# A change to a kernel

A Trainium2 kernel in raw Bass. Each change is traced through the code before it is run; then its result is given, and at the end why.

## The inputs

From the reference program:

~~~python
kernel_name = 'mk_adaln_attn_ffn_d1_seqx_r8_e2ea29'
~~~

The reference program's inputs, by name, type and shape:

~~~text
x: float32 [8, 128, 128]
fside_BxSxS_0: float32 [8, 128, 128]
itok_B_18_1004: int32 [8]
condB_tauraws: float32 [8]
cond_256: float32 [8, 32]
condB_bn2: float32 [8]
cond_1024: float32 [8, 128]
L0_cond_Wq: float32 [128, 128]
L0_cond_bq: float32 [128]
L0_cond_Wk: float32 [128, 128]
L0_cond_bk: float32 [128]
L0_cond_Wv: float32 [128, 128]
L0_cond_bv: float32 [128]
L0_cond_Wo: float32 [128, 128]
L0_cond_bo: float32 [128]
L0_cond_b_prev: float32 [1, 1, 128]
L0_cond_b_self: float32 [1, 1, 128]
L0_attn_wq: float32 [128, 128]
L0_attn_wkv: float32 [256, 128]
L0_attn_wo: float32 [128, 128]
L0_attn_gamma: float32 [128]
L0_attn_beta: float32 [128]
L0_cond2_tau_ctx: float32 []
L0_cond2_Wg: float32 [128, 256]
L0_cond2_bg: float32 [128]
L0_cond2_Wn1: float32 [32, 128]
L0_cond2_bn1: float32 [32]
L0_cond2_Wsoma: float32 [128, 128]
L0_cond2_bsoma: float32 [128]
L0_cond2_Wtemp: float32 [128, 128]
L0_cond2_btemp: float32 [128]
L0_cond2_Wout: float32 [128, 128]
L0_cond2_gamma: float32 [128]
L0_cond2_beta: float32 [128]
L0_ffn_W1: float32 [8, 128, 512]
L0_ffn_b1: float32 [8, 512]
L0_ffn_W2: float32 [8, 512, 128]
L0_ffn_b2: float32 [8, 128]
L0_ffn_Wr: float32 [128, 8]
L0_ffn_br: float32 [8]
~~~

## The kernel

This version passes the check below. Parts that the changes do not touch are left out, as marked.

~~~python
from contextlib import ExitStack
import concourse.bass as bass
from concourse import mybir
ALU = mybir.AluOpType
ACT = mybir.ActivationFunctionType
AX = mybir.AxisListType
F32 = mybir.dt.float32
BF16 = mybir.dt.bfloat16
I32 = mybir.dt.int32
U32 = mybir.dt.uint32
def fused_layer(nc, A, out):
    NB, T, D = A["x"].shape
    H = 16
    DH = D // H
    G = H // 4
    HALF = NB // 2
    HT = HALF * T
    NT = NB * T
    WINDOW = 16
    NE, _, FF = A["L0_ffn_W1"].shape
    FC = FF // 128
    ND = A["cond_1024"].shape[0]
    NH1 = A["cond_256"].shape[1]
    TILES = NT // 128 + NE - 1
    SCALE = float(DH) ** -0.5
    MASKED = -1.0e30
    EPS = 1e-5
    PRODUCTS = ((0, 1, 2, 0, 1, 0), (0, 0, 0, 1, 1, 2))
    NSLOT = len(PRODUCTS[0])
    NPROD = NSLOT * DH
    KROWS = 96
    SPAN = KROWS // DH
    RMASK, RSHIFT = KROWS - 1, KROWS - 3
    ctx = ExitStack()
    with ctx:
        sb = lambda name, shape, dt=F32: ctx.enter_context(nc.sbuf_tensor("t_" + name, shape, dt))
        sem = lambda name: ctx.enter_context(nc.semaphore(name))
        dram = lambda name, shape, dt=F32: nc.dram_tensor(name, shape, dt).ap()
# ... lines 39 to 59 left out
        ROW = 2 * D + 1
        GATE = 2 * D
        rows = sb("rows", [128, NB, ROW])
        x1, z = rows[:, :, 0:D], rows[:, :, D:2 * D]
# ... lines 64 to 72 left out
        RESIDUE_PARTS = 4
        BLOCK_ROWS = slice(1, 1 + 2 * (T // WINDOW), 2)
# ... lines 75 to 85 left out
        P = sb("P", [128, 3, 512])
# ... lines 87 to 101 left out
        mv = sb("mv", [128, NB, 2])
        rstd = sb("rstd", [128, NB])
        zshift = sb("zshift", [128, NB])
        mhalf = sb("mhalf", [128, NB])
        gamma1 = sb("gamma1", [128, D])
# ... lines 107 to 177 left out
        NG = 4
# ... lines 179 to 194 left out
        xb = x_tok
# ... lines 196 to 198 left out
        ps = [ctx.enter_context(nc.psum_tensor(f"ps{i}", [128, 512], F32)) for i in range(8)]
        MAX_BANKS, SCORE_BANKS, VALUE_BANKS = ps[0:2], ps[2:4], ps[4:6]
        AHEAD = 8
        UNITS = G * NB
        GROUPS = (range(0, HALF), range(HALF, NB - 1), range(NB - 1, NB))
        LAG_SCORES, LAG_VALUES = 9, 11
        LAG_PVTR, LAG_OUT = 13, 16
        NEGM_AT = G
        EMA_AT = 3 * G
        QK, VW = 1, 3
        HANDOFF = [half * HALF * G + HALF * G - 1 + LAG_OUT for half in range(2)]
        WINDOW_AT = UNITS + LAG_OUT - 1
        LAG_WVALUES, LAG_WOUT = 2, 5
        TURNS = WINDOW_AT + UNITS + LAG_WOUT
        FRONT_AT = WINDOW_AT + HALF * G - 1 + LAG_WOUT + 6
        HIDDEN_AT = WINDOW_AT + UNITS + 1
        def handoff(t, step):
            return [half for half in range(2) if t == HANDOFF[half] + step]
        order = [("trS2_0", 6), ("trX_0", 7), ("qT_0", 0), ("kT_0", 1), ("trS2_1", 4), ("trX_1", 5), ("qT_1", 2),
# ... lines 218 to 248 left out
        def job_wait_free(eng, name):
            bank, n = job[name]
            if n:
                eng.wait_ge(bank_read[bank], n)
        def job_full(ins, name):
            ins.then_inc(bank_full[job[name][0]], 1)
        def job_wait_full(eng, name):
            eng.wait_ge(bank_full[job[name][0]], job[name][1] + 1)
        def job_read(ins, name):
            ins.then_inc(bank_read[job[name][0]], 1)
        def job_wait_read(eng, name):
            eng.wait_ge(bank_read[job[name][0]], job[name][1] + 1)
# ... lines 261 to 284 left out
        stack_zero = [sem(f"stack_zero{i}") for i in range(2)]
        wdh_ready = sem("wdh_ready")
        rest_ready = sem("rest_ready")
        mid_ready = sem("mid_ready")
        mask_row_ready = sem("mask_row_ready")
        ld_wb, ld_wcr, ld_c, ld_f, ld_brow = sem("ld_wb"), sem("ld_wcr"), sem("ld_c"), sem("ld_f"), sem("ld_brow")
        ld_tau, ld_braw, ld_g1, ld_blend = sem("ld_tau"), sem("ld_braw"), sem("ld_g1"), sem("ld_blend")
        window_scores_full, window_scores_read = sem("window_scores_full"), sem("window_scores_read")
        vpad_clear = sem("vpad_clear")
        shift_ready, z_scaled = sem("shift_ready"), sem("z_scaled")
        stats_ready = sem("stats_ready")
        mv_ready, rstd_ready = sem("mv_ready"), sem("rstd_ready")
        x1_ready, xb_ready = sem("x1_ready"), sem("xb_ready")
        band_ready, residue_in = sem("band_ready"), [sem(f"residue_in{i}") for i in range(2)]
        ema_ready, tau_ready, diff_ready, ema_exp = sem("ema_ready"), sem("tau_ready"), sem("diff_ready"), sem("ema_exp")
        tau_abs, tau_exp = sem("tau_abs"), sem("tau_exp")
        wrg_ready, mean_ready = sem("wrg_ready"), sem("mean_ready")
        blend_exp, blend_ready = sem("blend_exp"), sem("blend_ready")
        gate_sig, gated_ready = sem("gate_sig"), sem("gated_ready")
        mod_sig, mod_ready = sem("mod_sig"), sem("mod_ready")
        blend_vector, blend_used, traces_read = sem("blend_vector"), sem("blend_used"), sem("traces_read")
        gated_soma_ready = sem("gated_soma_ready")
        lgm_sub, gexp_ready, onehot_ready, tmap_ready = sem("lgm_sub"), sem("gexp_ready"), sem("onehot_ready"), sem("tmap_ready")
        b_split, b_out = sem("b_split"), sem("b_out")
        z_zeroed, z_out = sem("z_zeroed"), sem("z_out")
# ... lines 310 to 318 left out
        half_of = lambda b: b // HALF
        whole = lambda which, n: P[:, n, :] if which == 0 and n < 2 else qf[:, which, :]
        tokens_of = lambda batches: slice(batches[0] * T, (batches[-1] + 1) * T)
        pair_head = lambda g, j: 8 * (g // 2) + 2 * j + g % 2
        quad_head = lambda g, j: 4 * j + g
        bc_mid = lambda ap, n: ap.unsqueeze(1).broadcast_to([ap.shape[0], n, ap.shape[1]])
        bc_last = lambda ap, n: ap.unsqueeze(2).broadcast_to([ap.shape[0], ap.shape[1], n])
        block = ctx.enter_context(nc.Block())
        @block.sync
        def _(sp):
            col = lambda a: a.rearrange("(p o) -> p o", o=1)
            def tokens_in(half):
                bs = slice(half * HALF, half * HALF + HALF)
                sp.dma_start(s2_tok[:, bs], A["fside_BxSxS_0"][bs].rearrange("b s c -> s b c")).then_inc(ld_s2[half], 16)
                sp.dma_start(x_tok[:, bs], A["x"][bs].rearrange("b s c -> s b c")).then_inc(ld_x[half], 16)
# ... lines 334 to 343 left out
            def constant_rows(half):
                sp.wait_ge(mask_row_in, 16)
                row = mask_row[:, half * HALF:half * HALF + HALF, :].rearrange("o b t -> o (b t)")
                sp.dma_start(Ks[RMASK:KROWS, half], bc_mid(row, H)).then_inc(rows_in[half], 16)
                sp.dma_start(Qs[RMASK:KROWS, half], bc_mid(ones_row[:, 0:HT], H)).then_inc(rows_in[half], 16)
                sp.dma_start(Ks[RSHIFT:RSHIFT + 1, half], bc_mid(ones_row[:, 0:HT], H)).then_inc(rows_in[half], 16)
            def stack_up(att, half):
                n = 2 * att + half
                for part in range(3):
                    for which, stack in enumerate((Qs, Ks)):
                        sp.wait_ge((high_ready, mid_ready, split_ready)[part], 2 * n + which + 1)
                        for slot in range(NSLOT):
                            if PRODUCTS[which][slot] == part:
                                sp.dma_start(stack[2 * slot:KROWS:SPAN, half], parts[:, half, which, part, :])\
                                    .then_inc(stack_in[half], 16)
                    if n == 0 and part == 0:
                        constant_rows(0)
# ... lines 361 to 375 left out
            sp.dma_start(b_raw, A["L0_ffn_b2"]).then_inc(ld_braw, 16)
            sp.dma_start(gamma1[:], A["L0_attn_gamma"].partition_broadcast(128)).then_inc(ld_g1, 16)
            sp.dma_start(beta1[:], A["L0_attn_beta"].partition_broadcast(128)).then_inc(ld_g1, 16)
            sp.dma_start(wc_raw[:, 0:2, :], A["L0_cond2_Wg"].rearrange("e (a c) -> e a c", a=2)).then_inc(ld_wcr, 16)
# ... lines 380 to 397 left out
            for k in range(2 * RESIDUE_PARTS):
                half, part = divmod(k, RESIDUE_PARTS)
                sp.wait_ge(scores_full, 2 * k + 2)
                hs = slice(part * H // RESIDUE_PARTS, (part + 1) * H // RESIDUE_PARTS)
                for stack, residue in ((Ks_all, key_residue), (Qs_all, query_residue)):
                    sp.dma_start(stack[KROWS:128, half, hs], bc_mid(residue[:], H // RESIDUE_PARTS)).then_inc(residue_in[half], 16)
            for half in range(2):
                sp.wait_ge(scores_full, G * HALF * (half + 1))
                for stack, blocks in ((Ks, key_block), (Qs, query_block)):
                    sp.dma_start(stack[BLOCK_ROWS, half], bc_mid(blocks[:], H)).then_inc(stack_in[half], 16)
                for row in (RMASK, RSHIFT):
                    sp.dma_start(Qs[row:row + 1, half], bc_mid(ones_row[:, HT:2 * HT], H)).then_inc(stack_in[half], 16)
                stack_up(1, half)
            sp.wait_ge(b_out, 16)
            sp.wait_ge(brow_zero, 1)
            sp.dma_start(b_rows[0:3], b_dram).then_inc(ld_brow, 16)
            sp.wait_ge(window_scores_full, G * NB)
            sp.dma_start(W1[:], A["L0_ffn_W1"].rearrange("e d f -> d e f")).then_inc(ld_f, 16)
            sp.dma_start(W2[:], A["L0_ffn_W2"].rearrange("e (k p) d -> p e k d", p=128)).then_inc(ld_f, 16)
            token_rows = z_dram[0:NT].rearrange("(b s) c -> s b c", b=NB)
            for half in range(2):
                bs = slice(half * HALF, half * HALF + HALF)
                sp.wait_ge(x1_ready, half + 1)
                sp.dma_start(token_rows[:, bs, 0:D], x1[:, bs, :]).then_inc(x1_out, 16)
            sp.wait_ge(z_scaled, 2)
            sp.wait_ge(gate_ready, 1)
            for half in range(2):
                bs = slice(half * HALF, half * HALF + HALF)
                sp.dma_start(token_rows[:, bs, D:ROW], rows[:, bs, D:ROW]).then_inc(z_out, 16)
        @block.gpsimd
        def _(pool):
            steps = [0]
            def link(ins):
                steps[0] += 1
                ins.then_inc(pool_step, 1)
                pool.wait_ge(pool_step, steps[0])
            link(pool.memset(ident[:], 1.0))
            def zero_rows(stack, half):
                pool.memset(stack[:, half].bitcast(F32), 0.0).then_inc(stack_zero[half], 1)
# ... lines 437 to 446 left out
            link(pool.tensor_copy(len_f[:], len_i[:]))
            pool.tensor_scalar(mask_rows[:], pos_rows[:], len_f[:, 0:1], MASKED, ALU.is_ge, ALU.mult)\
                .then_inc(mask_row_ready, 1)
            pool.wait_ge(mask_row_ready, 1)
            pool.dma_start(mask_row[:], mask_rows[:]).then_inc(mask_row_in, 16)
            def zero_values(half):
                bs = slice(half * HALF, half * HALF + HALF)
                link(pool.memset(v_pad[:, bs], 0.0))
                link(pool.memset(v_pad[:, bs, 0:H:2, DH:DH + 1], 1.0))
                pool.memset(v_pad[:, bs, 1:H:2, 16 + DH:17 + DH], 1.0).then_inc(vpad_zero, 1)
# ... lines 457 to 488 left out
            pool.wait_ge(b_split, 2)
            pool.tensor_tensor(b_parts[:, 2, :], b_rest[:], b_parts[:, 1, :], ALU.subtract).then_inc(b_split, 1)
            pool.wait_ge(ema_exp, 1)
            pool.affine_select(ema[:], ema[:], pattern=[[0, ND + 1], [1, 128]], compare_op=ALU.is_ge,
# ... lines 493 to 515 left out
            def clear_values(half):
                pool.wait_ge(pv_done, G * HALF * (half + 1))
                bs = slice(half * HALF, half * HALF + HALF)
                for g, (a, z_) in enumerate(((DH, DH + 1), (16, 17 + DH), (0, DH + 1), (16, 16 + DH))):
                    m = pool.memset(v_pad[:, bs, g:H:G, a:z_], 0.0)
                m.then_inc(vpad_clear, 1)
            pool.memset(b_rows[:], 0.0).then_inc(brow_zero, 1)
            clear_values(0)
            clear_values(1)
            pool.wait_ge(ld_g1, 32)
            job_wait_full(pool, "trX_1")
            pool.tensor_tensor(xb[:], x_tok[:], bc_mid(beta1[:], NB), ALU.add).then_inc(xb_ready, 1)
            def inverse_std(norm, batches):
                pool.wait_ge(mv_ready, norm * NB + batches[-1] + 1)
                bs = slice(batches[0], batches[-1] + 1)
                link(pool.tensor_scalar(rstd[:, bs], mv[:, bs, 1], EPS, None, ALU.add))
                pool.tensor_tensor(rstd[:, bs], rstd[:, bs], mhalf[:, bs], ALU.pow).then_inc(rstd_ready, 1)
            inverse_std(0, range(0, HALF))
            inverse_std(0, range(HALF, NB))
            inverse_std(1, GROUPS[0])
            job_wait_read(pool, "tg_2")
            job_wait_read(pool, "soma_1")
            cs = tokens_of(GROUPS[2])
            pool.tensor_tensor(gateT[:, cs], gateT[:, cs], somaT[:, cs], ALU.mult).then_inc(gated_soma_ready, 1)
            inverse_std(1, GROUPS[1])
            inverse_std(1, GROUPS[2])
            def fetch(i):
                pool.indirect_dma_start(out=zs[:, i, :], out_offset=None, in_=z_dram,
                                        in_offset=bass.IndirectOffsetOnAxis(perm[:, i:i + 1], 0)).then_inc(zs_in[i], 16)
            pool.wait_ge(z_zeroed, 16)
            pool.wait_ge(x1_out, 32)
# ... lines 547 to 560 left out
        def _(pe):
            def transposes(name, src, count, wait=None):
                job_wait_free(pe, name)
                for i in range(count):
                    m = pe.transpose(bank_of(name)[:, i * 128:(i + 1) * 128], src(i), ident[:])
                job_full(m, name)
            def dense(name, lhsT, rhs, cols_, start=True):
                job_wait_free(pe, name)
                m = pe.matmul(bank_of(name)[:, 0:cols_], lhsT, rhs, start=True, stop=True)
                job_full(m, name)
            def transpose_inputs(half):
                if half == 0:
                    pe.wait_ge(consts_ready, 1)
                pe.wait_ge(ld_s2[half], 16)
                transposes(f"trS2_{half}", lambda i: s2_tok[:, half * HALF + i, :], 4)
                pe.wait_ge(ld_x[half], 16)
                transposes(f"trX_{half}", lambda i: x_tok[:, half * HALF + i, :], 4)
            def project_q(half):
                cs = slice(half * HT, half * HT + HT)
                pe.wait_ge(s2b_ready, half + 1)
                dense(f"qT_{half}", w_dh[:, 0, :], s2bT[:, cs], HT)
            def project_k(half):
                cs = slice(half * HT, half * HT + HT)
                pe.wait_ge(xb_in_ready, half + 1)
                dense(f"kT_{half}", w_dh[:, 1, :], xbT[:, cs], HT)
            def project_self_k(half):
                dense(f"ks_{half}", w_dh[:, 1, :], s2bT[:, half * HT:half * HT + HT], HT)
            def sum_self(half):
                name = f"self_{half}"
                job_wait_read(pe, f"ks_{half}")
                pe.wait_ge(heads_ready, 1)
                job_wait_free(pe, name)
                for i in range(HALF):
                    m = pe.matmul(bank_of(name)[:, i * H:(i + 1) * H], prodT[:, half, i * T:(i + 1) * T], heads[:],
                                  start=True, stop=True)
                job_full(m, name)
            def four_batches(name, half, src, rhs):
                job_wait_free(pe, name)
                for i in range(HALF):
                    b = half * HALF + i
                    m = pe.matmul(bank_of(name)[:, i * D:(i + 1) * D], src[:, b * T:(b + 1) * T], rhs, start=True, stop=True)
                job_full(m, name)
            def router_job():
                pe.wait_ge(wrg_ready, 1)
                pe.wait_ge(mean_ready, 1)
                job_wait_free(pe, "wR")
                bank = bank_of("wR")
                pe.matmul(bank[:, 0:NE], mean_mat[:], wr_g[:], start=True, stop=True)
                m = pe.matmul(bank[:, NE:2 * NE], gb2[:, 1:2].broadcast_to([128, 128]), wr[:], start=True, stop=True)
                job_full(m, "wR")
            def stacked(stack, b, h):
                return stack[:, half_of(b), h, (b % HALF) * T:(b % HALF + 1) * T]
# ... lines 613 to 627 left out
            def turn_shift(b):
                name = f"negm_{b}"
                pe.wait_ge(negm_ready, b + 1)
                if b == 0:
                    pe.wait_ge(consts_ready, 2)
                job_wait_free(pe, name)
                job_full(pe.matmul(bank_of(name)[0:H, 0:T], negm[:, b, :], identb[:], start=True, stop=True), name)
# ... lines 635 to 662 left out
            def wide(name, lhsT, rhs):
                dense(name, lhsT, rhs, HT)
            def project_window_qk(half):
                job_wait_read(pe, f"attnT_{half * HALF + HALF - 1}")
                job_wait_read(pe, "wF")
                wide(f"bq_{half}", wF[:, 0, :], attnT[:, half * HT:half * HT + HT])
                wide(f"bk_{half}", wF[:, 1, :], attnT[:, half * HT:half * HT + HT])
            def project_window_v(half):
                four_batches(f"bv_{half}", half, attnT, wF[:, 2, :])
            def spread_blend(part):
                name = f"bl_{part}"
                job_wait_free(pe, name)
                for i in range(ND // 2):
                    d = part * (ND // 2) + i
                    m = pe.matmul(bank_of(name)[:, i * D:(i + 1) * D], bl_col[:, d:d + 1].broadcast_to([128, 128]), ident[:],
                                  start=True, stop=True)
                job_full(m, name)
# ... lines 680 to 719 left out
            def project_prev_v(half):
                job_wait_read(pe, f"trX_{half}")
                if half == 0:
                    pe.wait_ge(ld_wv, 16)
                four_batches(f"vp_{half}", half, xT, wqkv[:, 2, :])
            def project_self_v(half):
                job_wait_read(pe, f"trS2_{half}")
                four_batches(f"vs_{half}", half, s2T, wqkv[:, 2, :])
# ... lines 728 to 758 left out
            def window_values(b, g):
                u = b * G + g
                pe.wait_ge(window_scores_read, u + 1)
                if g == 0:
                    job_wait_read(pe, f"bv_{half_of(b)}")
                    pe.wait_ge(pv_read, NB + b - 1)
                for j in range(4):
                    m = pe.matmul(VALUE_BANKS[b % 2][32 * j:32 * j + 32, 0:T], v_pad[:, b, quad_head(g, j), :],
                                  P[:, (UNITS + u) % 3, j * T:(j + 1) * T], start=(g == 0), stop=(g == G - 1))
                m.then_inc(pv_done, 1)
            def window_out(b):
                pe.wait_ge(pv_read, NB + b + 1)
                if b == 0:
                    job_wait_read(pe, "wO")
                name = f"y_{b}"
                job_wait_free(pe, name)
                o = bank_of(name)[:, 0:D]
                pe.matmul(o, attnT[:, b * T:(b + 1) * T], wo[:], start=True, stop=False)
                job_full(pe.matmul(o, pv_sb[:, b % 2, 0:T], woT[:], start=False, stop=True), name)
            def by_batch(name, half, lhsT, rhs, n, batches=None):
                job_wait_free(pe, name)
                for i, b in enumerate(batches or range(half * HALF, half * HALF + HALF)):
                    for k in range(len(lhsT)):
                        m = pe.matmul(bank_of(name)[:, i * n:(i + 1) * n], lhsT[k](b), rhs[k], start=(k == 0),
                                      stop=(k == len(lhsT) - 1))
                job_full(m, name)
            tok = lambda src: lambda b: src[:, b * T:(b + 1) * T]
            def transpose_x1(half):
                pe.wait_ge(x1_ready, half + 1)
                transposes(f"x1T_{half}", lambda i: x1[:, half * HALF + i, :], 4)
            def context(half):
                if half == 0:
                    pe.wait_ge(ema_ready, 1)
                by_batch(f"ctxT_{half}", half, [lambda b: x1[:, b, :]], [ema[:, 0, :]], T)
            def hidden(half):
                if half == 0:
                    job_wait_read(pe, "wC1")
                    job_wait_read(pe, "wC2")
                job_wait_read(pe, f"x1T_{half}")
                name = f"h1_{half}"
                job_wait_free(pe, name)
                job_full(pe.matmul(bank_of(name)[0:NH1, :], wn1T[:], x1T[:, half * HT:half * HT + HT],
                                   start=True, stop=True), name)
            def input_gate(half):
                job_wait_read(pe, f"ctxT_{half}")
                by_batch(f"gate_{half}", half, [tok(x1T), tok(ctxT)], [wC[:, 0, :], wC[:, 1, :]], D)
            def modulation(half):
                job_wait_read(pe, f"h1_{half}")
                by_batch(f"mod_{half}", half, [tok(h1T)], [wn2T[:]], ND)
            def soma(half):
                wide(f"soma_{half}", wC[:, 2, :], x1T[:, half * HT:half * HT + HT])
            def traces(b):
                pe.wait_ge(blend_vector, b + 1)
                if b == 0:
                    pe.wait_ge(window_scores_read, UNITS)
                group = [b in batches for batches in GROUPS].index(True)
                i = b - GROUPS[group][0]
                for d in range(ND):
                    m = pe.matmul(ps[group][:, i * T:(i + 1) * T], Gb[:, b % NG, d, :],
                                  ema[:, 1 + d, :], start=(d == 0), stop=(d == ND - 1))
                m.then_inc(blend_used, 1)
            def gate_of(group):
                pe.wait_ge(traces_read, group + 1)
                cs = tokens_of(GROUPS[group])
                dense(f"tg_{group}", wC[:, 3, :], tempT[:, cs], cs.stop - cs.start)
            def output_of(group):
                pe.wait_ge(gated_soma_ready, group + 1)
                by_batch(f"o_{group}", None, [tok(gateT)], [wC[:, 4, :]], D, GROUPS[group])
# ... lines 827 to 885 left out
            def transpose_output(half):
                job_wait_read(pe, ("o_0", "o_2")[half])
                transposes(f"oT_{half}", lambda i: o_raw[:, half * HALF + i, :], 4)
            def router_logits(half):
                job_wait_read(pe, f"oT_{half}")
                by_batch(f"lg_{half}", half, [tok(oT)], [wr_g[:]], NE)
# ... lines 892 to 903 left out
            W = NB * NE
# ... lines 905 to 954 left out
        def _(act):
            def split_high(name, which, n, bias=None):
                job_wait_full(act, name)
                if n:
                    act.wait_ge(rest_ready, 2 * (n - 1) + which + 1)
                if n >= 2:
                    act.wait_ge(stack_in[n % 2], 16 * 2 * NSLOT)
                bank = bank_of(name)
                add = {} if bias is None else {"bias": bias}
                act.activation(parts[:, n % 2, which, 0, :], bank[:, 0:HT], ACT.Identity, **add).then_inc(high_ready, 1)
                job_read(act.activation(whole(which, n), bank[:, 0:HT], ACT.Identity, **add), name)
            def split_middle(which, n):
                act.wait_ge(rest_ready, 2 * n + which + 1)
                act.copy(parts[:, n % 2, which, 1, :], rest[:, which, :]).then_inc(mid_ready, 1)
# ... lines 969 to 975 left out
            def plain_inputs(half):
                cs = slice(half * HT, half * HT + HT)
                for name, dst, ready in ((f"trS2_{half}", s2T, s2b_ready), (f"trX_{half}", xT, xb_in_ready)):
                    act.wait_ge(ready, half + 1)
                    job_wait_full(act, name)
                    job_read(act.copy(dst[:, cs], bank_of(name)[:, 0:HT]), name)
# ... lines 982 to 988 left out
            def evac_self_v(half):
                name = f"vs_{half}"
                job_wait_full(act, name)
                bs = slice(half * HALF, half * HALF + HALF)
                job_read(act.copy(v_self[:, bs, :].rearrange("p b c -> p (b c)"), bank_of(name)[:, :]), name)
            def evac_prev_v(half):
                name = f"vp_{half}"
                bs = slice(half * HALF, half * HALF + HALF)
                job_wait_full(act, name)
                act.wait_ge(vpad_zero, half + 1)
                src = bank_of(name)[:, :].rearrange("p (b h d) -> p b h d", b=HALF, d=DH)
                for odd in range(2):
                    m = act.copy(v_pad[:, bs, odd:H:2, 16 * odd:16 * odd + DH], src[:, :, odd:H:2, :])
                job_read(m, name)
            def evac_blend(part):
                name = f"bl_{part}"
                job_wait_full(act, name)
                ds = slice(part * (ND // 2), (part + 1) * (ND // 2))
                job_read(act.copy(blend[:, ds, :].rearrange("p d c -> p (d c)"), bank_of(name)[:, :]), name)
# ... lines 1008 to 1041 left out
            def weights_of(u):
                act.wait_ge(scores_full, u + 1)
                if u == 0:
                    job_wait_read(act, "ks_0")
                    job_wait_read(act, "ks_1")
                if u >= 3:
                    act.wait_ge(pv_done, u - 2)
                act.activation(P[:, u % 3, :], SCORE_BANKS[u % 2][:, :], ACT.Exp, scale=SCALE).then_inc(scores_read, 1)
            def shift_row(b):
                name = f"negm_{b}"
                job_wait_full(act, name)
                job_read(act.copy(negmT[:, b, :], bank_of(name)[0:H, 0:T]), name)
                job_wait_read(act, name)
                if b >= 2:
                    act.wait_ge(shift_in[b % 2], 16 * (b // 2))
                act.dma_start(Qs[RSHIFT:RSHIFT + 1, half_of(b), :, (b % HALF) * T:(b % HALF + 1) * T], negmT[:, b, :])\
                    .then_inc(shift_in[b % 2], 16)
            def split_window_high(half):
                if half == 0:
                    job_wait_read(act, "wF")
                split_high(f"bq_{half}", 0, 2 + half, cols[:, BWQ:BWQ + 1])
                split_high(f"bk_{half}", 1, 2 + half, cols[:, BWK:BWK + 1])
            def split_window_middle(half):
                split_middle(0, 2 + half)
                split_middle(1, 2 + half)
            def window_weights(u):
                act.wait_ge(window_scores_full, u + 1)
                act.wait_ge(pv_done, UNITS + u - 2)
                act.activation(P[:, (UNITS + u) % 3, :], ps[u % 4][:, :], ACT.Sigmoid, scale=SCALE).then_inc(window_scores_read, 1)
            def window_pv(b):
                act.wait_ge(pv_done, G * (NB + b + 1))
                if b >= 2:
                    job_wait_full(act, f"y_{b-2}")
                else:
                    job_wait_full(act, f"pvtr_{NB-2+b}")
                act.copy(pv_sb[:, b % 2, 0:T], VALUE_BANKS[b % 2][:, 0:T]).then_inc(pv_read, 1)
            def evac(name, dst, rows=128):
                job_wait_full(act, name)
                job_read(act.copy(dst, bank_of(name)[0:rows, 0:HT]), name)
            cut = lambda buf, half: buf[:, half * HT:half * HT + HT]
            def gelu(name, buf, rows, bias, half):
                job_wait_full(act, name)
                job_read(act.activation(cut(buf, half), bank_of(name)[0:rows, :], ACT.Gelu,
                                        bias=cols[0:rows, bias:bias + 1]), name)
            def gate_sigmoid(half):
                bs = slice(half * HALF, half * HALF + HALF)
                job_wait_read(act, f"gate_{half}")
                act.activation(wgate[:, bs, :], wgate[:, bs, :], ACT.Sigmoid).then_inc(gate_sig, 1)
            def mod_sigmoid(half):
                bs = slice(half * HALF, half * HALF + HALF)
                job_wait_read(act, f"mod_{half}")
                act.activation(mod[:, bs, :], mod[:, bs, :], ACT.Sigmoid).then_inc(mod_sig, 1)
# ... lines 1094 to 1163 left out
            def evac_traces(group):
                act.wait_ge(blend_used, GROUPS[group][-1] + 1)
                cs = tokens_of(GROUPS[group])
                act.copy(tempT[:, cs], ps[group][:, 0:cs.stop - cs.start]).then_inc(traces_read, 1)
            def output_gate(group):
                name = f"tg_{group}"
                cs = tokens_of(GROUPS[group])
                job_wait_full(act, name)
                job_read(act.activation(gateT[:, cs], bank_of(name)[:, 0:cs.stop - cs.start], ACT.Sigmoid,
                                        bias=cols[:, BTEMP:BTEMP + 1]), name)
            def evac_output(group):
                name = f"o_{group}"
                batches = GROUPS[group]
                job_wait_full(act, name)
                job_read(act.copy(o_raw[:, batches[0]:batches[-1] + 1, :].rearrange("p b c -> p (b c)"),
                                  bank_of(name)[:, 0:len(batches) * D]), name)
# ... lines 1180 to 1185 left out
            evac_output(1)
            output_gate(2)
            evac("oT_0", cut(oT, 0))
            evac_output(2)
            def scale_z(half):
                act.wait_ge(shift_ready, half + 1)
                for b in range(half * HALF, half * HALF + HALF):
                    m = act.activation(z[:, b, :], o_raw[:, b, :], ACT.Identity, scale=rstd[:, b:b + 1],
                                       bias=zshift[:, b:b + 1])
                m.then_inc(z_scaled, 1)
            evac("oT_1", cut(oT, 1))
            scale_z(0)
            scale_z(1)
            act.wait_ge(lgm_sub, 1)
            act.activation(gexp[:], gexp[:], ACT.Exp).then_inc(gexp_ready, 1)
            for n in range(TILES):
                act.wait_ge(h_full, n + 1)
                if n >= 2:
                    act.wait_ge(y_full, n - 1)
                for c in range(FC):
                    cs = slice(c * 128, (c + 1) * 128)
                    m = act.activation(hsT[:, n % 2, cs], ps[n % 2][:, cs], ACT.Gelu, bias=b1_tile[:, n % 2, c:c + 1])
                m.then_inc(h_read, 1)
        @block.vector
        def _(dve):
            counts = {}
            def link(ins, s=dve_step):
                counts[id(s)] = counts.get(id(s), 0) + 1
                ins.then_inc(s, 1)
                dve.wait_ge(s, counts[id(s)])
            def link_job(ins, name):
                job_read(ins, name)
                job_wait_read(dve, name)
            def evac_transposes(name, dst):
                job_wait_full(dve, name)
                job_read(dve.tensor_copy(dst, bank_of(name)[:, 0:HT]), name)
            dve.memset(Qs[:, 0].bitcast(F32), 0.0).then_inc(stack_zero[0], 1)
            def biased_input(name, half, dst, bias, ready):
                job_wait_full(dve, f"{name}_{half}")
                dve.tensor_scalar(dst[:, half * HT:half * HT + HT], bank_of(f"{name}_{half}")[:, 0:HT],
                                  cols[:, bias:bias + 1], None, ALU.add).then_inc(ready, 1)
# ... lines 1227 to 1231 left out
            def split_rest(name, which, n):
                dve.wait_ge(high_ready, 2 * n + which + 1)
                job_wait_read(dve, name)
                if n:
                    dve.wait_ge(mid_ready, 2 * (n - 1) + which + 1)
                link(dve.tensor_tensor(rest[:, which, :], whole(which, n), parts[:, n % 2, which, 0, :], ALU.subtract), rest_ready)
            def split_low(which, n):
                dve.wait_ge(mid_ready, 2 * n + which + 1)
                link(dve.tensor_tensor(parts[:, n % 2, which, 2, :], rest[:, which, :], parts[:, n % 2, which, 1, :], ALU.subtract),
                     split_ready)
            def split_both(names, n):
                split_rest(names[0], 0, n)
                split_rest(names[1], 1, n)
                split_low(0, n)
                split_low(1, n)
            def self_product(half):
                name = f"ks_{half}"
                job_wait_full(dve, name)
                job_read(dve.scalar_tensor_tensor(prodT[:, half, :], bank_of(name)[:, 0:HT], cols[:, BK:BK + 1], whole(0, half),
                                                  ALU.add, ALU.mult), name)
            def self_scores(half):
                name = f"self_{half}"
                bs = slice(half * HALF, half * HALF + HALF)
                job_wait_full(dve, name)
                link_job(dve.tensor_copy(s_self[:, bs, :].rearrange("p b h -> p (b h)"), bank_of(name)[:, 0:HALF * H]), name)
# ... lines 1257 to 1269 left out
            def row_max(b, g):
                u = b * G + g
                dve.wait_ge(max_scores_full, u + 1)
                dve.tensor_reduce(mx[:, b, 4 * g:4 * g + 4], MAX_BANKS[u % 2][:, :].rearrange("p (j t) -> p j t", j=4),
                                  AX.X, ALU.max).then_inc(max_scores_read, 1)
            def shift(b):
                dve.wait_ge(max_scores_read, G * (b + 1))
                link(dve.tensor_tensor(mx[:, b, :], mx[:, b, :], s_self[:, b, :], ALU.max))
                link(dve.tensor_scalar(negm[:, b, :], mx[:, b, :], -1.0, None, ALU.mult), negm_ready)
                dve.tensor_tensor(sshift[:, b, :], s_self[:, b, :], negm[:, b, :], ALU.add).then_inc(sshift_ready, 1)
            def normalise(b, step):
                name = f"pvtr_{b}"
                k = b % 2
# ... lines 1283 to 1301 left out
            def small_constants(i):
                if i == 1:
                    job_wait_full(dve, "blT")
                    link(dve.tensor_reduce(bl_one[:], bank_of("blT")[:, 0:ND], AX.X, ALU.max))
                    job_read(dve.tensor_scalar(bl_col[:], bank_of("blT")[:, 0:ND], bl_one[:, 0:1], None, ALU.subtract), "blT")
                if i == 2:
                    dve.wait_ge(tau_exp, 2)
                    link(dve.scalar_tensor_tensor(tau2[:], tau[:], -1.0, tau2[:], ALU.mult, ALU.subtract), tau_ready)
                    dve.wait_ge(blend_exp, 1)
                    link(dve.tensor_reduce(bl_one[:], bl_col[:], AX.X, ALU.add))
                    link(dve.reciprocal(bl_inv[:], bl_one[:]))
                    dve.tensor_scalar(bl_col[:], bl_col[:], bl_inv[:, 0:1], None, ALU.mult).then_inc(blend_ready, 1)
                if i == 6:
                    job_wait_full(dve, "wR")
                    dve.tensor_tensor(br_bc[:], bank_of("wR")[:, NE:2 * NE], br_bc[:], ALU.add)
                    job_read(dve.tensor_tensor(wr_g[:], wr_g[:], bank_of("wR")[:, 0:NE], ALU.subtract), "wR")
                if i == 5:
                    dve.wait_ge(ld_c, 16 * 9)
                    dve.tensor_scalar(wr_g[:], wr[:], gb2[:, 0:1], None, ALU.mult).then_inc(wrg_ready, 1)
            def window_v(half):
                name = f"bv_{half}"
# ... lines 1323 to 1325 left out
                    job_wait_read(dve, "vF")
                bias = bv_bc[:].rearrange("p (h d) -> p h d", d=DH).unsqueeze(1)
                src = bank_of(name)[:, :].rearrange("p (b h d) -> p b h d", b=HALF, d=DH)
                for g in range(G):
                    m = dve.tensor_tensor(v_pad[:, half * HALF:half * HALF + HALF, g:H:G, g * DH:(g + 1) * DH],
                                          src[:, :, g:H:G, :], bias[:, :, g:H:G, :].broadcast_to([128, HALF, H // G, DH]),
                                          ALU.add)
                job_read(m, name)
            def statistics(src, b, n):
                dve.bn_stats(stats[:, b, :], src).then_inc(stats_ready, 1)
                dve.wait_ge(stats_ready, n + 1)
                dve.bn_aggr(mv[:, b, :], stats[:, b, :]).then_inc(mv_ready, 1)
            def norm_half(n, buf, half, gamma, into, addend, done):
                bs = slice(half * HALF, half * HALF + HALF)
                dve.wait_ge(rstd_ready, n + 1)
                for b in range(half * HALF, half * HALF + HALF):
                    m = dve.tensor_scalar(buf[:, b, :], buf[:, b, :], mv[:, b, 0:1], rstd[:, b:b + 1],
                                          ALU.subtract, ALU.mult)
                link(m)
                link(dve.tensor_tensor(buf[:, bs, :], buf[:, bs, :], bc_mid(gamma[:], HALF), ALU.mult))
                link(dve.tensor_tensor(into[:, bs, :], buf[:, bs, :], addend, ALU.add), done)
            def residual(b):
                if b == 0:
                    job_wait_read(dve, "wO")
                name = f"y_{b}"
                job_wait_full(dve, name)
                link_job(dve.tensor_tensor(x1[:, b, :], bank_of(name)[:, 0:D], bo_bc[:], ALU.add), name)
                statistics(x1[:, b, :], b, b)
            def add_norm(half):
                if half == 0:
                    dve.wait_ge(ld_g1, 32)
                    dve.wait_ge(xb_ready, 1)
                norm_half(half, x1, half, gamma1, x1, xb[:, half * HALF:half * HALF + HALF, :], x1_ready)
            def gate_sums(half):
                name = f"gate_{half}"
                bs = slice(half * HALF, half * HALF + HALF)
                job_wait_full(dve, name)
                job_read(dve.tensor_tensor(wgate[:, bs, :], bank_of(name)[:, :].rearrange("p (b c) -> p b c", b=HALF),
                                           bc_mid(bg_bc[:], HALF), ALU.add), name)
            def mod_sums(half):
                bs = slice(half * HALF, half * HALF + HALF)
                name = f"mod_{half}"
                job_wait_full(dve, name)
                job_read(dve.tensor_tensor(mod[:, bs, :], bank_of(name)[:, 0:HALF * ND].rearrange("p (b c) -> p b c", b=HALF),
                                           bc_mid(bn2_bc[:], HALF), ALU.add), name)
            def gated_inputs(half):
                bs = slice(half * HALF, half * HALF + HALF)
                dve.wait_ge(gate_sig, half + 1)
                dve.tensor_tensor(wgate[:, bs, :], wgate[:, bs, :], x1[:, bs, :], ALU.mult).then_inc(gated_ready, 1)
            def modulate(half):
                bs = slice(half * HALF, half * HALF + HALF)
                dve.wait_ge(mod_sig, half + 1)
                dve.tensor_scalar(mod[:, bs, :], mod[:, bs, :], 0.5, None, ALU.add).then_inc(mod_ready, 1)
            def blended(b):
                if b % HALF == 0:
                    dve.wait_ge(gated_ready, half_of(b) + 1)
                    dve.wait_ge(mod_ready, half_of(b) + 1)
                if b >= NG:
                    dve.wait_ge(blend_used, b - NG + 1)
                for d in range(ND):
                    m = dve.scalar_tensor_tensor(Gb[:, b % NG, d, :], wgate[:, b, :], mod[:, b, d:d + 1],
                                                 blend[:, d, :], ALU.mult, ALU.mult)
                m.then_inc(blend_vector, 1)
            def gated_soma(group):
                cs = tokens_of(GROUPS[group])
                job_wait_read(dve, f"tg_{group}")
                job_wait_read(dve, f"soma_{half_of(GROUPS[group][0])}")
                dve.tensor_tensor(gateT[:, cs], gateT[:, cs], somaT[:, cs], ALU.mult).then_inc(gated_soma_ready, 1)
            for t in range(TURNS + 1):
                if t < UNITS:
                    row_max(t // G, t % G)
                    if t % G == G - 1 and t >= G:
                        shift(t // G)
                if t == 1:
# ... lines 1400 to 1412 left out
                for half in handoff(t, VW + 1):
                    window_v(half)
                for step in range(3):
                    u = t - LAG_PVTR - step
                    if 0 <= u < UNITS and u % G == G - 1:
                        normalise(u // G, step)
                if t == WINDOW_AT + LAG_WVALUES + UNITS:
                    dve.wait_ge(pv_done, G * 2 * NB)
                    dve.wait_ge(pv_read, 2 * NB - 1)
                    job_wait_full(dve, f"y_{NB-3}")
                    dve.tensor_copy(pv_sb[:, (NB - 1) % 2, 0:T], VALUE_BANKS[(NB - 1) % 2][:, 0:T]).then_inc(pv_read, 1)
                u = t - WINDOW_AT - LAG_WOUT - 1
                if 0 <= u < UNITS and u % G == G - 1:
                    residual(u // G)
                    if u // G == HALF - 1:
                        add_norm(0)
                if t == FRONT_AT + 3:
                    dve.wait_ge(ld_c, 16 * 9)
                    gate_sums(0)
                if t == FRONT_AT + 5:
                    gated_inputs(0)
            mod_sums(0)
            modulate(0)
            add_norm(1)
            job_wait_read(dve, "bl_0")
            job_wait_read(dve, "bl_1")
            for b in range(NB):
                blended(b)
                if b == 3:
                    gate_sums(1)
                    mod_sums(1)
                    modulate(1)
                    gated_inputs(1)
                if b == HALF + 2:
                    gated_soma(0)
            def statistics_z(group):
                job_wait_read(dve, f"o_{group}")
                for b in GROUPS[group]:
                    statistics(o_raw[:, b, :], b, NB + b)
            statistics_z(0)
            gated_soma(1)
            statistics_z(1)
            statistics_z(2)
            for half in range(2):
                name = f"lg_{half}"
                bs = slice(half * HALF, half * HALF + HALF)
                dve.wait_ge(rstd_ready, (3, 5)[half])
                dve.scalar_tensor_tensor(zshift[:, bs], mv[:, bs, 0], -1.0, rstd[:, bs], ALU.mult, ALU.mult)\
                    .then_inc(shift_ready, 1)
                job_wait_full(dve, name)
                link_job(dve.tensor_tensor(lg[:, bs, :], bank_of(name)[:, 0:HALF * NE].rearrange("p (b c) -> p b c", b=HALF),
                                           bc_last(rstd[:, bs], NE), ALU.mult), name)
            link(dve.tensor_tensor(lg[:], lg[:], bc_mid(br_bc[:], NB), ALU.add))
            dve.wait_ge(rank_consts, 1)
            link(dve.tensor_reduce(lgm[:], lg[:], AX.X, ALU.max))
            dve.tensor_tensor(gexp[:], lg[:], bc_last(lgm[:], NE), ALU.subtract).then_inc(lgm_sub, 1)
            link(dve.tensor_tensor(cand[:], lg[:], bc_last(lgm[:], NE), ALU.is_equal))
            link(dve.tensor_tensor(cand[:], cand[:], bc_mid(em8[:], NB), ALU.mult))
            link(dve.tensor_reduce(emin[:], cand[:], AX.X, ALU.min))
            onehot = onehotb[:, NB:]
# ... lines 1473 to 1478 left out
            W = NB * NE
            link(dve.tensor_tensor(cmp[:], bc_last(bank[:, W:W + NE], NB), bc_mid(k128[:], NE), ALU.is_gt))
            link(dve.tensor_reduce(tiles_e[:], cmp[:], AX.X, ALU.add))
            link(dve.tensor_tensor(cmp[:], tri8[:], bc_mid(tiles_e[:], NE), ALU.mult))
            link(dve.tensor_reduce(excl[:], cmp[:], AX.X, ALU.add))
            link_job(dve.scalar_tensor_tensor(cand[:], bc_mid(excl[:], NB), 128.0,
                                              bank[:, 0:W].rearrange("p (b e) -> p b e", e=NE), ALU.mult, ALU.add), "rank")
            link(dve.tensor_tensor(cand[:], cand[:], onehot, ALU.mult))
            link(dve.tensor_reduce(slotf[:], cand[:], AX.X, ALU.add))
            dve.wait_ge(token_no, 1)
            link(dve.tensor_tensor(reached[:], bc_last(slotf[:], TILES + 1), bc_mid(tile_starts[:], NB), ALU.is_ge))
            dve.tensor_tensor(in_tile[:], reached[:, :, 0:TILES], reached[:, :, 1:TILES + 1], ALU.subtract)
            link(dve.tensor_reduce(tile_f[:], reached[:], AX.X, ALU.add))
            dve.tensor_scalar(token_in[:, :, 0, :], in_tile[:], token_col[:, 0:1], None, ALU.mult)
            link(dve.scalar_tensor_tensor(place[:], tile_f[:], -128.0, slotf[:], ALU.mult, ALU.add))
            dve.tensor_tensor(token_in[:, :, 1, :], in_tile[:], bc_last(batch_base[:], TILES), ALU.mult)
            dve.tensor_tensor(place_hot[:], bc_last(place[:], 128), bc_mid(places[:], NB), ALU.is_equal)\
                .then_inc(place_ready, 1)
            link(dve.tensor_tensor(incl[:], excl[:], tiles_e[:], ALU.add))
# ... lines 1498 to 1505 left out
            for i in range(TILES + 2):
                if i < TILES:
# ... lines 1508 to 1514 left out
                    dve.tensor_scalar(zsT[:, i % 2, :], ps[4 + i % 2][:, 0:128], gb2[:, 0:1], gb2[:, 1:2],
                                      ALU.mult, ALU.add).then_inc(zT_read, 1)
                if i >= 2:
                    n = i - 2
                    dve.wait_ge(y_full, n + 1)
                    dve.scalar_tensor_tensor(ys[:, n, :], ps[6 + n % 2][:, 0:D], zs[:, n, GATE:GATE + 1],
                                             zs[:, n, 0:D], ALU.mult, ALU.add).then_inc(y_read, 1)
_OUTS = [((8, 128, 128), "float32")]
def kernel(**inputs):
# ... lines 1524 to 1529 left out
    for name, a in inputs.items():
# ... lines 1531 to 1534 left out
        args[name] = nc.dram_tensor(f"in_{name}_dram", a.shape, _mybir.dt.from_np(a.dtype), kind="ExternalInput").ap()
    shape, dtype = _OUTS[0]
    o = nc.dram_tensor("out_0_dram", shape, _mybir.dt.from_np(_np.dtype(dtype)), kind="ExternalOutput").ap()
# ... lines 1538 to 1541 left out
~~~

## The check

Each version is built for the chip and then run in the instruction-level simulator with its race detector on. The run must end, and the outputs must be finite and agree with the reference within bounds. A version can fail by a data race, a semaphore race, a deadlock, NaN or inf, wrong values, a read of memory that it has not written, or a refusal by the build. The simulator fills memory that was never written with NaN and refuses most reads of bytes that still belong to an earlier tile.

## Change 1, to the kernel above

~~~diff
--- before.py
+++ after.py
@@ -294,7 +294,7 @@
         shift_ready, z_scaled = sem("shift_ready"), sem("z_scaled")
         stats_ready = sem("stats_ready")
         mv_ready, rstd_ready = sem("mv_ready"), sem("rstd_ready")
-        x1_ready, xb_ready = sem("x1_ready"), sem("xb_ready")
+        x1_ready, x1_scaled, xb_ready = sem("x1_ready"), sem("x1_scaled"), sem("xb_ready")
         band_ready, residue_in = sem("band_ready"), [sem(f"residue_in{i}") for i in range(2)]
         ema_ready, tau_ready, diff_ready, ema_exp = sem("ema_ready"), sem("tau_ready"), sem("diff_ready"), sem("ema_exp")
         tau_abs, tau_exp = sem("tau_abs"), sem("tau_exp")
@@ -417,7 +417,7 @@
             token_rows = z_dram[0:NT].rearrange("(b s) c -> s b c", b=NB)
             for half in range(2):
                 bs = slice(half * HALF, half * HALF + HALF)
-                sp.wait_ge(x1_ready, half + 1)
+                sp.wait_ge(x1_ready, HALF * (half + 1))
                 sp.dma_start(token_rows[:, bs, 0:D], x1[:, bs, :]).then_inc(x1_out, 16)
             sp.wait_ge(z_scaled, 2)
             sp.wait_ge(gate_ready, 1)
@@ -530,8 +530,6 @@
                 bs = slice(batches[0], batches[-1] + 1)
                 link(pool.tensor_scalar(rstd[:, bs], mv[:, bs, 1], EPS, None, ALU.add))
                 pool.tensor_tensor(rstd[:, bs], rstd[:, bs], mhalf[:, bs], ALU.pow).then_inc(rstd_ready, 1)
-            inverse_std(0, range(0, HALF))
-            inverse_std(0, range(HALF, NB))
             inverse_std(1, GROUPS[0])
             job_wait_read(pool, "tg_2")
             job_wait_read(pool, "soma_1")
@@ -784,7 +782,7 @@
                 job_full(m, name)
             tok = lambda src: lambda b: src[:, b * T:(b + 1) * T]
             def transpose_x1(half):
-                pe.wait_ge(x1_ready, half + 1)
+                pe.wait_ge(x1_ready, HALF * (half + 1))
                 transposes(f"x1T_{half}", lambda i: x1[:, half * HALF + i, :], 4)
             def context(half):
                 if half == 0:
@@ -1195,9 +1193,9 @@
                 m.then_inc(z_scaled, 1)
             evac("oT_1", cut(oT, 1))
             scale_z(0)
-            scale_z(1)
             act.wait_ge(lgm_sub, 1)
             act.activation(gexp[:], gexp[:], ACT.Exp).then_inc(gexp_ready, 1)
+            scale_z(1)
             for n in range(TILES):
                 act.wait_ge(h_full, n + 1)
                 if n >= 2:
@@ -1335,15 +1333,6 @@
                 dve.bn_stats(stats[:, b, :], src).then_inc(stats_ready, 1)
                 dve.wait_ge(stats_ready, n + 1)
                 dve.bn_aggr(mv[:, b, :], stats[:, b, :]).then_inc(mv_ready, 1)
-            def norm_half(n, buf, half, gamma, into, addend, done):
-                bs = slice(half * HALF, half * HALF + HALF)
-                dve.wait_ge(rstd_ready, n + 1)
-                for b in range(half * HALF, half * HALF + HALF):
-                    m = dve.tensor_scalar(buf[:, b, :], buf[:, b, :], mv[:, b, 0:1], rstd[:, b:b + 1],
-                                          ALU.subtract, ALU.mult)
-                link(m)
-                link(dve.tensor_tensor(buf[:, bs, :], buf[:, bs, :], bc_mid(gamma[:], HALF), ALU.mult))
-                link(dve.tensor_tensor(into[:, bs, :], buf[:, bs, :], addend, ALU.add), done)
             def residual(b):
                 if b == 0:
                     job_wait_read(dve, "wO")
@@ -1351,11 +1340,19 @@
                 job_wait_full(dve, name)
                 link_job(dve.tensor_tensor(x1[:, b, :], bank_of(name)[:, 0:D], bo_bc[:], ALU.add), name)
                 statistics(x1[:, b, :], b, b)
-            def add_norm(half):
-                if half == 0:
+            def add_norm(b, step):
+                if b == 0 and step == 0:
                     dve.wait_ge(ld_g1, 32)
                     dve.wait_ge(xb_ready, 1)
-                norm_half(half, x1, half, gamma1, x1, xb[:, half * HALF:half * HALF + HALF, :], x1_ready)
+                if step == 0:
+                    dve.wait_ge(mv_ready, b + 1)
+                    dve.scalar_tensor_tensor(x1[:, b, :], x1[:, b, :], mv[:, b, 0:1], gamma1[:], ALU.subtract, ALU.mult)\
+                        .then_inc(x1_scaled, 1)
+                if step == 1:
+                    dve.wait_ge(x1_scaled, b + 1)
+                    dve.wait_ge(rstd_ready, b + 1)
+                    dve.scalar_tensor_tensor(x1[:, b, :], x1[:, b, :], rstd[:, b:b + 1], xb[:, b, :], ALU.mult, ALU.add)\
+                        .then_inc(x1_ready, 1)
             def gate_sums(half):
                 name = f"gate_{half}"
                 bs = slice(half * HALF, half * HALF + HALF)
@@ -1371,6 +1368,7 @@
             def gated_inputs(half):
                 bs = slice(half * HALF, half * HALF + HALF)
                 dve.wait_ge(gate_sig, half + 1)
+                dve.wait_ge(x1_ready, HALF * (half + 1))
                 dve.tensor_tensor(wgate[:, bs, :], wgate[:, bs, :], x1[:, bs, :], ALU.mult).then_inc(gated_ready, 1)
             def modulate(half):
                 bs = slice(half * HALF, half * HALF + HALF)
@@ -1424,8 +1422,10 @@
                 u = t - WINDOW_AT - LAG_WOUT - 1
                 if 0 <= u < UNITS and u % G == G - 1:
                     residual(u // G)
-                    if u // G == HALF - 1:
-                        add_norm(0)
+                    add_norm(u // G, 0)
+                u = t - WINDOW_AT - LAG_WOUT - 3
+                if 0 <= u < UNITS and u % G == G - 1:
+                    add_norm(u // G, 1)
                 if t == FRONT_AT + 3:
                     dve.wait_ge(ld_c, 16 * 9)
                     gate_sums(0)
@@ -1433,7 +1433,8 @@
                     gated_inputs(0)
             mod_sums(0)
             modulate(0)
-            add_norm(1)
+            add_norm(NB - 1, 1)
+            dve.wait_ge(x1_ready, NB)
             job_wait_read(dve, "bl_0")
             job_wait_read(dve, "bl_1")
             for b in range(NB):
@@ -1456,7 +1457,7 @@
             for half in range(2):
                 name = f"lg_{half}"
                 bs = slice(half * HALF, half * HALF + HALF)
-                dve.wait_ge(rstd_ready, (3, 5)[half])
+                dve.wait_ge(rstd_ready, (NB + 1, NB + 3)[half])
                 dve.scalar_tensor_tensor(zshift[:, bs], mv[:, bs, 0], -1.0, rstd[:, bs], ALU.mult, ALU.mult)\
                     .then_inc(shift_ready, 1)
                 job_wait_full(dve, name)
~~~

### Trace

1. Hunks in order.
   - Semaphore line: adds `x1_scaled`.
   - sync: the `x1_out` stores wait `x1_ready >= HALF * (half + 1)`, that is 4 and 8, formerly 1 and 2.
   - gpsimd: both `inverse_std(0, ...)` calls go. They wrote `rstd` and incremented `rstd_ready`.
   - tensor: `transpose_x1` waits 4 and 8 on `x1_ready`.
   - scalar: `scale_z(1)` moves behind the `gexp` exponential.
   - vector: `norm_half` goes. `add_norm(b, step)` works per batch on `x1`, `mv`, `gamma1`, `rstd`, `xb`. `gated_inputs` gains an `x1_ready` wait.
   - vector loop: step 0 runs right after `residual`, step 1 two turns later. The last batch's step 1 runs after the loop, followed by a wait for `x1_ready >= NB`.
   - vector tail: the `zshift` waits become `rstd_ready` (9, 11), formerly (3, 5).

2. Constants: `_OUTS` gives eight batches of 128 tokens and D = 128, so NB = 8, HALF = 4, T = 128, DH = 8, G = 4, UNITS = 32. GROUPS are batches 0-3, 4-6 and 7. With W = WINDOW_AT, TURNS = W + 32 + 5 and the loop's last t is W + 37.

3. Is the new step 0 legal and ordered? `scalar_tensor_tensor(x1[:, b, :], x1[:, b, :], mv[:, b, 0:1], gamma1[:], ALU.subtract, ALU.mult)` has two SBUF tensor inputs, both starting at partition 0, and a fp32 [128,1] pointer scalar. The Trainium skill's quadrant hazard concerns two SBUF inputs that start in different quadrants, which is not the case here. `residual(b)` ends with `link_job`, which waits for the x1 write. `bn_stats` reads x1, and `dve.wait_ge(stats_ready, n + 1)` proves that read finished before x1 is overwritten. `dve.wait_ge(mv_ready, b + 1)` covers the `mv` read, and `ld_g1 >= 32` covers gamma. Step 0 closes.

4. Is step 1 legal and scheduled for every batch? It computes (x1 * rstd) + xb, with in-place output; `x1_scaled >= b + 1` orders it after step 0. Turn arithmetic: u = t - W - 8, so batch 0 (u = 3) runs at t = W + 11, batch 3 (u = 15) at W + 23, batch 6 (u = 27) at W + 35. Batch 7 would need u = 31, t = W + 39, beyond the last turn W + 37; `add_norm(NB - 1, 1)` after the loop supplies it. Its step 0 runs with the residual at u = t - W - 6 = 31, t = W + 37, inside the loop. Each batch gets both steps exactly once, so `x1_ready` could reach 8.

5. Arithmetic order: ((x1 - mean) * gamma) * rstd + xb, against the old ((x1 - mean) * rstd) * gamma + xb. `rstd` is per partition and gamma per column, so the products agree but for rounding.

6. Do the x1 consumers count properly? sync, `transpose_x1` and `gated_inputs` all wait 4 or 8, and x1 batches are issued in order on one engine, each with one increment. `gated_inputs(0)` falls at FRONT_AT + 5 = W + 15 + 5 + 6 + 5 = W + 31, later in program order than batch 3's step 1 at W + 23, so its wait stands behind its own producers. Nothing goes wrong here by itself.

7. `scale_z(1)` after the exponential: the `lg` chain on vector waits on `gexp_ready` and the ranks, not on `z_scaled` in any printed line. The stores wait `z_scaled >= 2`, reached after both calls. `shift_ready` for half 1 is incremented in the vector loop before `lgm_sub`, so this order adds no cycle.

8. Now the inputs of step 1: `dve.wait_ge(rstd_ready, b + 1)` needs 1 for batch 0, up to 8 for batch 7. Who increments `rstd_ready`? The printed increment is in `inverse_std`: `pool.tensor_tensor(rstd[:, bs], ..., ALU.pow).then_inc(rstd_ready, 1)`. After the removal its callers are `inverse_std(1, GROUPS[0])`, `inverse_std(1, GROUPS[1])` and `inverse_std(1, GROUPS[2])`: three increments in all. No hunk adds a producer of the first norm's rstd on any engine.

9. Could an unprinted line hold one? The unprinted lines are common to both versions. The old counts settle the matter: two norm-0 calls plus `GROUPS[0]` make 3, and two more make 5, which is exactly the old `(3, 5)[half]`. An unseen increment before those points would have let the old `rstd_ready >= 3` pass before the norm-1 values of half 0 were there. The hunk offsets also agree: after the gpsimd hunk they stay at -2 (784 to 782, 1195 to 1193, 1335 to 1333), so no lines were inserted between. The new counts 9 and 11 presume eight norm-0 increments that no changed line makes.

10. Can a norm-1 increment release batch 0 by accident? `inverse_std(1, GROUPS[0])` starts with `pool.wait_ge(mv_ready, norm * NB + batches[-1] + 1)` = 8 + 3 + 1 = 12. `mv_ready` comes from `statistics`, in program order on vector. At t = W + 9 residual(0) brings it to 1; residual(1) is due at u = 7, t = W + 13. At t = W + 11 vector stops in `add_norm(0, 1)` on `rstd_ready >= 1`, with `mv_ready` at 1.

11. The cycle: gpsimd holds for `mv_ready >= 12`, whose further increments all lie behind vector's wait; vector holds for `rstd_ready >= 1`, whose first increment lies behind gpsimd's wait. Both waits sit on in-order instruction streams, so neither can be passed over. sync then holds for `x1_ready >= 4`, and tensor's `transpose_x1(0)` for the same; x1_ready stays 0.

12. Could something else be met first? Up to W + 11 the new vector work is only batch 0's step 0, closed in step 3. Its `xb_ready` wait is fed by gpsimd after `clear_values(1)`, which needs `pv_done >= 32`; the residuals already require later `pv_done` work, so that wait can be met. No removed ordering exposes x1 earlier, since its readers wait for counts never reached. One extra semaphore is the only allocation; the total in use cannot be formed from the printed lines.

13. Forecast: the new per-batch arithmetic is sound, but the first norm's producer of `rstd` and of `rstd_ready` was removed with nothing in its place. On every schedule vector should stop at batch 0's step 1 and gpsimd at `mv_ready >= 12`, which points to a deadlock.

Verdict before the run: it deadlocks (chance of passing: 3 in 100).

### Result

The version deadlocked.

~~~text
DeadlockException: Deadlock detected!
simulate(): machine quiescent with 47 timeline(s) still parked — deadlock:
  core 0 I-1449: parked on SemWait { wait: SyncWait { sync_type: semaphore, id: 115, ant_name: Some("bank_read7"), wait_mode: sem_ge_imm, wait_value: Some(24), wait_reg: None }, receive_overhead_ns: 29 }
  core 0 I-217: parked on SemWait { wait: SyncWait { sync_type: semaphore, id: 168, ant_name: Some("window_scores_full"), wait_mode: sem_ge_imm, wait_value: Some(32), wait_reg: None }, receive_overhead_ns: 0 }
  core 0 I-3075: parked on SemWait { wait: SyncWait { sync_type: semaphore, id: 168, ant_name: Some("window_scores_full"), wait_mode: sem_ge_imm, wait_value: Some(22), wait_reg: None }, receive_overhead_ns: 4 }
[cut]
~~~

## Trying a fix

Steps 8 to 11 found it: `rstd_ready` lost its norm-0 producer. In the cut message, `window_scores_full` at 32 is sync's wait before loading `W1` and 22 is scalar's `window_weights(21)`; both, and likely `bank_read7` at 24, are downstream. Eight one-batch increments on gpsimd are missing.

~~~diff
--- before.py
+++ after.py
@@ -531,4 +531,6 @@
                 link(pool.tensor_scalar(rstd[:, bs], mv[:, bs, 1], EPS, None, ALU.add))
                 pool.tensor_tensor(rstd[:, bs], rstd[:, bs], mhalf[:, bs], ALU.pow).then_inc(rstd_ready, 1)
+            for b in range(NB):
+                inverse_std(0, range(b, b + 1))
             inverse_std(1, GROUPS[0])
             job_wait_read(pool, "tg_2")
~~~

Batch b now waits only for `mv_ready >= b + 1`, already behind `residual(b)`, so step 1 can proceed. Eight increments plus three give the 9 and 11 that the tail expects. Vector's wait for `x1_ready >= NB` orders the norm-0 reads before norm 1 rewrites `mv` and `rstd`. The columns in flight are disjoint. The remaining risk is a tensor or scalar order in left-out lines that the later `x1_ready` or moved `scale_z(1)` disturbs. Chance of passing: 90 in 100.

The patched version passed the check.

The run confirms that eight one-batch increments let the program finish with correct values; it was not run on a chip. It does not show which instruction held `bank_read7` >= 24, a reading that rests on left-out lines. The printed part of the message names neither `rstd_ready` nor `mv_ready`; that cycle is read from the code, and the pass after restoring only its increments bears it out. The patch cures the fault and gives up no part of the change. No other printed place shows the same slip. No run tested the moved `scale_z(1)` alone, so its order is not proven separately.

## Why change 1 failed

The rule is that a counted wait needs a producer whose own waits can be met without passing it. Before the change, the two deleted calls supplied the counts 1 and 2 that `norm_half` awaited, and each asked only for `mv_ready` counts that vector had issued before that wait. By the code a chip would hang too (not run); the Trainium skill's "Debugging Trainium Hangs" lists unsatisfiable semaphore waits as a cause.

The trace in hindsight. The forecast was right. Steps 8, 10 and 11 decided it: three remaining increments, and a gpsimd wait for 12 facing vector's wait for 1.

Step 11 is false in "sync then holds for `x1_ready >= 4`, and tensor's `transpose_x1(0)` for the same". The message has sync at an earlier wait in its stream, on `window_scores_full`, and tensor likely held for a bank. The cycle itself is unaffected. Step 3 is false in "`residual(b)` ends with `link_job`": `residual` ends with `statistics`, which follows `link_job`. The order it argues for still holds, because `link_job` waits for the x1 write before `bn_stats` reads it.

The deadlock settles step 9's doubt: no left-out line made up for the removed increments. The pass of the patched version supports steps 3 to 7 on the new arithmetic and turn order.

To carry over. When a change alters the count of a wait or drops calls that raised its semaphore, list the remaining increments and check that those the wait needs can be made without passing that wait.
